# A change to a kernel

A Trainium2 kernel in Tile for eight cores. Each change is traced through the code before it is run; then its result is given, and at the end why.

## The inputs

From the reference program:

~~~python
kernel_name = 'mk_adj_resnorm_d2_adj_512_022de6'
def setup_float32(seed: int = 0):
    np.random.seed(seed)
    _w = jnp.asarray
    def _rec_inputs():
        import jax
        import jax.numpy as jnp
        _gk = jax.random.key(0)
        x = -0.0002928 + 1 * jax.random.normal(jax.random.fold_in(_gk, 1), (32, 512, 512), jnp.float32)
        _w = (1.0 + jnp.arange(512, dtype=jnp.float32)) ** -0.5
        _w = _w / _w.mean()
        _pij = jnp.clip(0.03125 * _w[:, None] * _w[None, :], 0.0, 1.0)
        _a = jax.random.uniform(jax.random.fold_in(_gk, 2), (512, 512)) < _pij
        _a = jnp.logical_or(_a, jnp.eye(512, dtype=bool))
        _af = _a.astype(jnp.float32)
        adj = _af
        return x, adj
    x, adj = _rec_inputs()
    def _L0_gnn_setup():
        import jax, jax.numpy as jnp
        import numpy as np
        B, N, D = (4, 2048, 512)
        H, HD = (8, 64)
        key = jax.random.key(0)
        ks = jax.random.split(key, 6)
        x = jax.random.normal(ks[0], (B, N, D), dtype=jnp.float32)
        adj = (jax.random.uniform(ks[1], (N, N)) < 0.1).astype(jnp.float32)
        adj = jnp.maximum(adj, jnp.eye(N, dtype=jnp.float32))
        s = 0.02
        Wq = jax.random.normal(ks[2], (D, H * HD), dtype=jnp.float32) * s
        Wk = jax.random.normal(ks[3], (D, H * HD), dtype=jnp.float32) * s
        Wv = jax.random.normal(ks[4], (D, H * HD), dtype=jnp.float32) * s
        bq = jnp.zeros((H * HD,), dtype=jnp.float32)
        bk = jnp.zeros((H * HD,), dtype=jnp.float32)
        bv = jnp.zeros((H * HD,), dtype=jnp.float32)
        return {'x': x, 'adj': adj, 'Wq': Wq, 'bq': bq, 'Wk': Wk, 'bk': bk, 'Wv': Wv, 'bv': bv}
    _L0_gnn_all = _L0_gnn_setup()
    _L0_gnn_in = {k: v for k, v in _L0_gnn_all.items() if k in ('Wq', 'bq', 'Wk', 'bk', 'Wv', 'bv', )}
    del _L0_gnn_all
    def _L1_gnn_setup():
        import jax, jax.numpy as jnp
        import numpy as np
        B, N, F_IN, F_OUT = (16, 2048, 512, 512)
        key = jax.random.key(0)
        k1, k2, k3 = jax.random.split(key, 3)
        x = jax.random.normal(k1, (B, N, F_IN), dtype=jnp.float32)
        adj = jax.random.uniform(k2, (N, N), dtype=jnp.float32)
        bound = np.sqrt(6.0 / F_OUT)
        weight = jax.random.uniform(k3, (F_IN, F_OUT), dtype=jnp.float32, minval=-bound, maxval=bound)
        bias = jnp.zeros((F_OUT,), dtype=jnp.float32)
        return {'x': x, 'adj': adj, 'weight': weight, 'bias': bias}
    _L1_gnn_all = _L1_gnn_setup()
    _L1_gnn_in = {k: v for k, v in _L1_gnn_all.items() if k in ('weight', 'bias', )}
    del _L1_gnn_all
    return {
        "x": x,
        "adj": adj,
        "L0_gnn_Wq": _L0_gnn_in["Wq"],
        "L0_gnn_bq": _L0_gnn_in["bq"],
        "L0_gnn_Wk": _L0_gnn_in["Wk"],
        "L0_gnn_bk": _L0_gnn_in["bk"],
        "L0_gnn_Wv": _L0_gnn_in["Wv"],
        "L0_gnn_bv": _L0_gnn_in["bv"],
        "L1_gnn_weight": _L1_gnn_in["weight"],
        "L1_gnn_bias": _L1_gnn_in["bias"],
    }
def setup_inputs():
    return {k: jnp.asarray(v).astype(jnp.bfloat16) for k, v in setup_float32(0).items()}
~~~

## The kernel

This version passes the check below.

~~~python
import concourse.bass as bass
import concourse.tile as tile
from concourse import mybir
from concourse.libnrt import get_dma_mask_from_physical, logical_to_physical_core_id, PhysicalAddress
from concourse.masks import make_identity
BF = mybir.dt.bfloat16
F32 = mybir.dt.float32
ALU = mybir.AluOpType
ACTF = mybir.ActivationFunctionType
ET = mybir.EngineType
NB = 4
NT = 4
NC = 4
H = 8
HD = 64
def input_shard_spec():
    return {"x": (("core_a", "core_b", "hbm"), None, None)}
def rank0_route(arm):
    lead = arm.logical - arm.logical % 8
    phys = logical_to_physical_core_id(lead, arm.node_id_4)
    pa = PhysicalAddress.from_phys(phys, node_id=arm.node_id_4)
    return phys, pa
def kernel(tc, ins, outs):
    nc = tc.nc
    out = outs[0]
    x, adj = ins["x"], ins["adj"]
    groups = [list(range(8))]
    from contextlib import ExitStack
    with ExitStack() as st:
        const = st.enter_context(tc.sbuf_pool(name="const", bufs=1))
        io = st.enter_context(tc.sbuf_pool(name="io", bufs=2))
        work = st.enter_context(tc.sbuf_pool(name="work", bufs=2))
        pp = st.enter_context(tc.sbuf_pool(name="pp", bufs=6))
        small = st.enter_context(tc.sbuf_pool(name="small", bufs=8))
        ps_s = st.enter_context(tc.psum_pool(name="ps_s", bufs=2))
        ps_o = st.enter_context(tc.psum_pool(name="ps_o", bufs=2))
        ps_p = st.enter_context(tc.psum_pool(name="ps_p", bufs=2))
        dram = st.enter_context(tc.tile_pool(name="dram", bufs=1, space=bass.MemoryType.DRAM))
        ident = const.tile([128, 128], BF, name="ident")
        make_identity(nc, ident[:])
        xs = []
        for b in range(NB):
            xt = const.tile([128, NT, 512], BF, name=f"x{b}")
            xs.append(xt)
        def load_x(b, eng):
            eng.dma_start(out=xs[b][:], in_=x[b].rearrange("(p t) c -> p t c", t=NT))
        wt = {}
        def load_w(name, eng):
            t = const.tile([128, NC, 512], BF, name=name)
            eng.dma_start(out=t[:], in_=ins[name].rearrange("(k p) o -> p k o", p=128))
            wt[name] = t
        adj_sb = const.tile([128, NT, 512], BF, name="adj_sb")
        bqk = const.tile([128, 2, NC], BF, name="bqk")
        bqk_f = const.tile([128, 2, NC], F32, name="bqk_f")
        bv_b = const.tile([128, 512], BF, name="bv_b")
        bg_b = const.tile([128, 512], BF, name="bg_b")
        load_x(0, nc.sync)
        load_w("L0_gnn_Wq", nc.scalar)
        load_w("L0_gnn_Wk", nc.sync)
        load_w("L0_gnn_Wv", nc.scalar)
        nc.sync.dma_start(out=adj_sb[:], in_=adj.rearrange("(p t) m -> p t m", t=NT))
        nc.gpsimd.dma_start(out=bqk[:, 0, :], in_=ins["L0_gnn_bq"].rearrange("(k p) -> p k", p=128))
        nc.gpsimd.dma_start(out=bqk[:, 1, :], in_=ins["L0_gnn_bk"].rearrange("(k p) -> p k", p=128))
        nc.gpsimd.dma_start(out=bv_b[:], in_=ins["L0_gnn_bv"][:].partition_broadcast(128))
        nc.gpsimd.dma_start(out=bg_b[:], in_=ins["L1_gnn_bias"][:].partition_broadcast(128))
        load_w("L1_gnn_weight", nc.sync)
        load_x(1, nc.scalar)
        load_x(2, nc.sync)
        load_x(3, nc.sync)
        nc.vector.tensor_copy(bqk_f[:], bqk[:])
        maskT = const.tile([128, NT, 512], BF, name="maskT")
        anT = const.tile([128, NT, 512], BF, name="anT")
        mhalf = const.tile([128, NT], F32, name="mhalf")
        nc.vector.memset(mhalf[:], -0.5)
        deg = const.tile([128, NT], F32, name="deg")
        dinv = const.tile([128, NT], F32, name="dinv")
        dpos = const.tile([128, NT], F32, name="dpos")
        diag = const.tile([128, NT, 128], BF, name="diag")
        def prep_adj():
            nc.vector.tensor_reduce(out=deg[:], in_=adj_sb[:], axis=mybir.AxisListType.X, op=ALU.add)
            nc.vector.tensor_scalar(out=dpos[:], in0=deg[:], scalar1=0.0, scalar2=None, op0=ALU.is_gt)
            nc.vector.tensor_scalar(out=dinv[:], in0=deg[:], scalar1=1e-30, scalar2=None, op0=ALU.max)
            nc.gpsimd.tensor_tensor(out=dinv[:], in0=dinv[:], in1=mhalf[:], op=ALU.pow)
            nc.vector.tensor_tensor(out=dinv[:], in0=dinv[:], in1=dpos[:], op=ALU.mult)
            for t in range(NT):
                nc.gpsimd.tensor_scalar(out=diag[:, t, :], in0=ident[:], scalar1=dinv[:, t:t + 1], scalar2=None, op0=ALU.mult)
            for m in range(NT):
                pt = ps_p.tile([128, 512], BF, name="ptT", tag="p")
                for t in range(NT):
                    src = adj_sb[:, t, :].rearrange("p (q m) -> p m q", m=NT)[:, m, :]
                    nc.tensor.transpose(pt[:, t * 128:(t + 1) * 128], src, ident[:])
                nc.vector.tensor_scalar(out=maskT[:, m, :], in0=pt[:], scalar1=0.0, scalar2=None, op0=ALU.not_equal)
            for m in range(NT):
                pt = ps_p.tile([128, 512], F32, name="ptA", tag="p")
                for t in range(NT):
                    src = adj_sb[:, t, :].rearrange("p (q m) -> p m q", m=NT)[:, m, :]
                    nc.tensor.matmul(pt[:, t * 128:(t + 1) * 128], src, diag[:, t, :], start=True, stop=True)
                nc.vector.tensor_scalar(out=anT[:, m, :], in0=pt[:], scalar1=dinv[:, m:m + 1], scalar2=None, op0=ALU.mult)
        rz_all = const.tile([128, NB, 4, 2, 4], F32, name="rz_all")
        S = [dict() for _ in range(NB)]
        def make_proj(b):
            d = S[b]
            xb = xs[b]
            units = []
            def xT_unit(c):
                def f():
                    if c == 0:
                        d["xT"] = work.tile([128, NC, 512], BF, name="xT")
                    pt = ps_p.tile([128, 512], BF, name="ptx", tag="p")
                    for t in range(NT):
                        nc.tensor.transpose(pt[:, t * 128:(t + 1) * 128], xb[:, t, c * 128:(c + 1) * 128], ident[:])
                    nc.vector.tensor_copy(d["xT"][:, c, :], pt[:])
                return f
            def qk_unit(which, m):
                w = wt["L0_gnn_Wq" if which == 0 else "L0_gnn_Wk"]
                def f():
                    if which == 0 and m == 0:
                        d["qT"] = work.tile([128, NC, 512], BF, name="qT")
                        d["kT"] = work.tile([128, NC, 512], BF, name="kT")
                    dst = d["qT" if which == 0 else "kT"]
                    pt = ps_p.tile([128, 512], F32, name="ptq", tag="p")
                    for c in range(NC):
                        nc.tensor.matmul(pt[:], w[:, c, m * 128:(m + 1) * 128], d["xT"][:, c, :], start=(c == 0), stop=(c == NC - 1))
                    nc.scalar.activation(dst[:, m, :], pt[:], ACTF.Identity, bias=bqk_f[:, which, m:m + 1])
                return f
            def v_unit(t):
                def f():
                    if t == 0:
                        d["v"] = work.tile([128, NT, H, HD + 1], BF, name="v")
                        nc.gpsimd.memset(d["v"][:, :, :, HD:HD + 1], 1.0)
                    pt = ps_p.tile([128, 512], F32, name="ptv", tag="p")
                    for c in range(NC):
                        nc.tensor.matmul(pt[:], d["xT"][:, c, t * 128:(t + 1) * 128], wt["L0_gnn_Wv"][:, c, :], start=(c == 0), stop=(c == NC - 1))
                    nc.vector.tensor_tensor(out=d["v"][:, t, :, 0:HD], in0=pt[:].rearrange("p (h e) -> p h e", h=H),
                                            in1=bv_b[:].rearrange("p (h e) -> p h e", h=H), op=ALU.add)
                return f
            for c in range(NC):
                units.append(xT_unit(c))
            for m in range(NC):
                units.append(qk_unit(0, m))
                units.append(qk_unit(1, m))
            for t in range(NT):
                units.append(v_unit(t))
            return units
        def rstd_of(src, n=512):
            stats = small.tile([128, 6], F32, name="stats")
            nc.vector.bn_stats(out=stats[:], in_=src)
            mv = small.tile([128, 2], F32, name="mv")
            nc.vector.bn_aggr(out=mv[:], in_=stats[:])
            rs = small.tile([128, 1], F32, name="rs")
            nc.vector.tensor_scalar(out=rs[:], in0=mv[:, 1:2], scalar1=1e-5, scalar2=None, op0=ALU.add)
            nc.gpsimd.tensor_tensor(out=rs[:], in0=rs[:], in1=mhalf[:, 0:1], op=ALU.pow)
            return mv, rs
        def emit_s(b, pair, j):
            d = S[b]
            s = ps_s.tile([128, 2, 512], F32, name="s")
            for hh in range(2):
                lo = hh * 64
                nc.tensor.matmul(s[:, hh, :], d["kT"][lo:lo + 64, pair, j * 128:(j + 1) * 128],
                                 d["qT"][lo:lo + 64, pair, :], start=True, stop=True)
            p = pp.tile([128, 2, 512], BF, name="p")
            nc.scalar.activation(p[:], s[:], ACTF.Exp, scale=0.125)
            eng = nc.gpsimd if j == 1 else nc.vector
            eng.tensor_tensor(out=p[:], in0=p[:], in1=maskT[:, j:j + 1, :].to_broadcast([128, 2, 512]), op=ALU.mult)
            return p
        def emit_av(b, pair, j, p):
            d = S[b]
            if j == 0:
                d["o"] = [ps_o.tile([128, 2, 2, HD + 1], F32, name="o") for _ in range(2)]
            for half in range(2):
                for ib in range(2):
                    i = half * 2 + ib
                    for hh in range(2):
                        nc.tensor.matmul(d["o"][half][:, ib, hh, :], p[:, hh, i * 128:(i + 1) * 128],
                                         d["v"][:, j, 2 * pair + hh, :], start=(j == 0 and ib == 0 and hh == 0), stop=(j == NT - 1 and ib == 1 and hh == 1))
        def emit_norm(b, pair):
            d = S[b]
            if pair == 0:
                d["r"] = work.tile([128, NT, 512], BF, name="r")
            for half in range(2):
                o = d["o"][half]
                rz = rz_all[:, b, pair, half, :].rearrange("p (i h o) -> p i h o", i=2, h=2)
                nc.vector.reciprocal(rz, o[:, :, :, HD:HD + 1])
                dst = d["r"][:, 2 * half:2 * half + 2, pair * 128:(pair + 1) * 128].rearrange("p i (h e) -> p i h e", h=2)
                nc.vector.tensor_tensor(out=dst, in0=o[:, :, :, 0:HD], in1=rz.to_broadcast([128, 2, 2, HD]), op=ALU.mult)
        def make_gcn(b):
            d = S[b]
            units = []
            def ln1(t):
                def f():
                    if t == 0:
                        d["x1"] = work.tile([128, NT, 512], BF, name="x1")
                        d["x1b"] = work.tile([128, NT, 512], BF, name="x1b")
                    r = d["r"][:, t, :]
                    nc.gpsimd.tensor_tensor(out=r, in0=r, in1=xs[b][:, t, :], op=ALU.add)
                    mv, rs = rstd_of(r)
                    nc.vector.tensor_scalar(out=d["x1"][:, t, :], in0=r, scalar1=mv[:, 0:1], scalar2=rs[:],
                                            op0=ALU.subtract, op1=ALU.mult)
                    nc.gpsimd.tensor_tensor(out=d["x1b"][:, t, :], in0=d["x1"][:, t, :], in1=bg_b[:], op=ALU.add)
                return f
            def g1(k):
                def f():
                    if k == 0:
                        d["uT"] = work.tile([128, NC, 512], BF, name="uT")
                    pt = ps_p.tile([128, 512], F32, name="ptu", tag="p")
                    for m in range(NT):
                        nc.tensor.matmul(pt[:], d["x1"][:, m, k * 128:(k + 1) * 128], anT[:, m, :], start=(m == 0), stop=(m == NT - 1))
                    nc.scalar.copy(d["uT"][:, k, :], pt[:])
                return f
            def g2(t):
                def f():
                    if t == 0:
                        d["y"] = io.tile([128, NT, 512], BF, name="yout")
                    pt = ps_p.tile([128, 512], F32, name="pty", tag="p")
                    for k in range(NC):
                        nc.tensor.matmul(pt[:], d["uT"][:, k, t * 128:(t + 1) * 128], wt["L1_gnn_weight"][:, k, :], start=(k == 0), stop=(k == NC - 1))
                    y = work.tile([128, 512], BF, name="ytmp")
                    nc.vector.tensor_tensor(out=y[:], in0=pt[:], in1=d["x1b"][:, t, :], op=ALU.add)
                    mv, rs = rstd_of(y[:])
                    nc.vector.tensor_scalar(out=d["y"][:, t, :], in0=y[:], scalar1=mv[:, 0:1], scalar2=rs[:],
                                            op0=ALU.subtract, op1=ALU.mult)
                return f
            for t in range(NT):
                units.append(ln1(t))
            for k in range(NC):
                units.append(g1(k))
            for t in range(NT):
                units.append(g2(t))
            units.append(lambda: send(b))
            return units
        recv = [dram.tile([8, 128, NT * 512], BF, name=f"recv{b}") for b in range(NB)]
        coll = tc.collective(replica_groups=groups, shared_outs=[r[:] for r in recv], sems=NB)
        cc = coll.__enter__()
        def send(b):
            y = S[b]["y"]
            yf = y[:].rearrange("p t c -> p (t c)")
            for arm in tc.SwitchCoreId([ET.Pool, ET.SP], n=256):
                rank = arm.logical % 8
                phys0, pa0 = rank0_route(arm)
                mask = get_dma_mask_from_physical(int(arm) % 128, phys0)
                if rank == 0:
                    if b == 0:
                        cc.wait_entry_barrier(synchronizes=[])
                    nc.sync.dma_start(out=out[b].rearrange("(p t) c -> p (t c)", t=NT), in_=yf)
                    inc = 0
                    for r in range(1, 8):
                        ph = logical_to_physical_core_id(arm.logical + r, arm.node_id_4)
                        inc += get_dma_mask_from_physical(ph, phys0).bit_count()
                    cc.wait_inc(cc.sems[b], inc, acquire=[recv[b][:]])
                    for r in range(1, 8):
                        nc.sync.dma_start(out=out[r * NB + b].rearrange("(p t) c -> p (t c)", t=NT), in_=recv[b][r])
                else:
                    cc.remote_dma(recv[b][rank], yf, remote_sem=cc.sems[b], pid=pa0.pnc, routing_id=pa0.rid,
                                  dma_engine_mask=mask)
        for u in make_proj(0):
            u()
        prep_adj()
        steps = [(pair, j) for pair in range(4) for j in range(NT)]
        for b in range(NB):
            fill = []
            if b > 0:
                fill += make_gcn(b - 1)
            if b + 1 < NB:
                fill += make_proj(b + 1)
            n = len(steps)
            done = 0
            prev = None
            for k, (pair, j) in enumerate(steps):
                p = emit_s(b, pair, j)
                if prev is not None:
                    emit_av(b, *prev)
                    if prev[1] == NT - 1:
                        emit_norm(b, prev[0])
                prev = (pair, j, p)
                want = (k + 1) * len(fill) // n
                while done < want:
                    fill[done]()
                    done += 1
            emit_av(b, *prev)
            emit_norm(b, prev[0])
        for u in make_gcn(NB - 1):
            u()
        coll.__exit__(None, None, None)
~~~

## The check

Each version is built for the chip and then run in the instruction-level simulator with its race detector on. The run must end, and the outputs must be finite and agree with the reference within bounds. A version can fail by a data race, a semaphore race, a deadlock, NaN or inf, wrong values, a read of memory that it has not written, or a refusal by the build. The simulator fills memory that was never written with NaN and refuses most reads of bytes that still belong to an earlier tile. Tile gives a tile its slot at its first write; tiles of one tag take their slots in the order in which the code first writes them, while other ready work may be reordered; a deadlock over slots is found when the kernel is built.

## Change 1, to the kernel above

~~~diff
--- before.py
+++ after.py
@@ -36,47 +36,64 @@
         ps_o = st.enter_context(tc.psum_pool(name="ps_o", bufs=2))
         ps_p = st.enter_context(tc.psum_pool(name="ps_p", bufs=2))
         dram = st.enter_context(tc.tile_pool(name="dram", bufs=1, space=bass.MemoryType.DRAM))
-        ident = const.tile([128, 128], BF, name="ident")
-        make_identity(nc, ident[:])
-        xs = []
-        for b in range(NB):
-            xt = const.tile([128, NT, 512], BF, name=f"x{b}")
-            xs.append(xt)
-        def load_x(b, eng):
-            eng.dma_start(out=xs[b][:], in_=x[b].rearrange("(p t) c -> p t c", t=NT))
-        wt = {}
+        xs = [const.tile([128, NT, 512], BF, name=f"x{b}") for b in range(NB)]
+        def xr(b):
+            return x[b].rearrange("(p t) c -> p t c", t=NT)
+        wt = {n: const.tile([128, NC, 512], BF, name=n) for n in
+              ("L0_gnn_Wq", "L0_gnn_Wk", "L0_gnn_Wv", "L1_gnn_weight")}
         def load_w(name, eng):
-            t = const.tile([128, NC, 512], BF, name=name)
-            eng.dma_start(out=t[:], in_=ins[name].rearrange("(k p) o -> p k o", p=128))
-            wt[name] = t
+            eng.dma_start(out=wt[name][:], in_=ins[name].rearrange("(k p) o -> p k o", p=128))
         adj_sb = const.tile([128, NT, 512], BF, name="adj_sb")
         bqk = const.tile([128, 2, NC], BF, name="bqk")
         bqk_f = const.tile([128, 2, NC], F32, name="bqk_f")
         bv_b = const.tile([128, 512], BF, name="bv_b")
         bg_b = const.tile([128, 512], BF, name="bg_b")
-        load_x(0, nc.sync)
-        load_w("L0_gnn_Wq", nc.scalar)
-        load_w("L0_gnn_Wk", nc.sync)
-        load_w("L0_gnn_Wv", nc.scalar)
+        ident = const.tile([128, 128], BF, name="ident")
+        warm = const.tile([128, 512], BF, name="warm")
+        mhalf = const.tile([128, NT], F32, name="mhalf")
+        maskT = const.tile([128, NT, 512], BF, name="maskT")
+        anT = const.tile([128, NT, 512], BF, name="anT")
+        deg = const.tile([128, NT], F32, name="deg")
+        dinv = const.tile([128, NT], F32, name="dinv")
+        dpos = const.tile([128, NT], F32, name="dpos")
+        diag = const.tile([128, NT, 128], BF, name="diag")
+        rz_all = const.tile([128, NB, 4, 2, 4], F32, name="rz_all")
+        actw = const.tile([128, 1], F32, name="actw")
+        vs = []
+        for i in range(2):
+            v = const.tile([128, NT, H, HD + 1], BF, name=f"v{i}")
+            vs.append(v)
+        recv = [dram.tile([8, 128, NT * 512], BF, name=f"recv{b}") for b in range(NB)]
+        coll = tc.collective(replica_groups=groups, shared_outs=[r[:] for r in recv], sems=NB)
+        cc = coll.__enter__()
+        man = tc.manual_schedule(engines={ET.PE, ET.Activation, ET.DVE, ET.Pool, ET.SP})
+        man.__enter__()
+        nc.vector.memset(warm[:], 0.0)
+        nc.vector.memset(mhalf[:], -0.5)
+        nc.vector.memset(actw[:], 0.0)
+        nc.sync.dma_start(out=xs[0][:, 0:2, :], in_=xr(0)[:, 0:2, :])
+        nc.scalar.dma_start(out=xs[0][:, 2:4, :], in_=xr(0)[:, 2:4, :])
+        load_w("L0_gnn_Wq", nc.sync)
+        load_w("L0_gnn_Wk", nc.scalar)
+        make_identity(nc, ident[:])
         nc.sync.dma_start(out=adj_sb[:], in_=adj.rearrange("(p t) m -> p t m", t=NT))
         nc.gpsimd.dma_start(out=bqk[:, 0, :], in_=ins["L0_gnn_bq"].rearrange("(k p) -> p k", p=128))
         nc.gpsimd.dma_start(out=bqk[:, 1, :], in_=ins["L0_gnn_bk"].rearrange("(k p) -> p k", p=128))
         nc.gpsimd.dma_start(out=bv_b[:], in_=ins["L0_gnn_bv"][:].partition_broadcast(128))
         nc.gpsimd.dma_start(out=bg_b[:], in_=ins["L1_gnn_bias"][:].partition_broadcast(128))
+        for i in range(2):
+            nc.gpsimd.memset(vs[i][:, :, :, HD:HD + 1], 1.0)
+        load_w("L0_gnn_Wv", nc.scalar)
+        nc.scalar.activation(actw[:], actw[:], ACTF.Exp)
+        nc.sync.dma_start(out=xs[1][:], in_=xr(1))
         load_w("L1_gnn_weight", nc.sync)
-        load_x(1, nc.scalar)
-        load_x(2, nc.sync)
-        load_x(3, nc.sync)
-        nc.vector.tensor_copy(bqk_f[:], bqk[:])
-        maskT = const.tile([128, NT, 512], BF, name="maskT")
-        anT = const.tile([128, NT, 512], BF, name="anT")
-        mhalf = const.tile([128, NT], F32, name="mhalf")
-        nc.vector.memset(mhalf[:], -0.5)
-        deg = const.tile([128, NT], F32, name="deg")
-        dinv = const.tile([128, NT], F32, name="dinv")
-        dpos = const.tile([128, NT], F32, name="dpos")
-        diag = const.tile([128, NT, 128], BF, name="diag")
-        def prep_adj():
+        nc.sync.dma_start(out=xs[2][:], in_=xr(2))
+        nc.sync.dma_start(out=xs[3][:], in_=xr(3))
+        pw = ps_p.tile([128, 512], F32, name="pw", tag="p")
+        for i in range(6):
+            nc.tensor.matmul(pw[:], warm[:, 0:128], warm[:], start=True, stop=True)
+        S = [dict() for _ in range(NB)]
+        def adj_stats():
             nc.vector.tensor_reduce(out=deg[:], in_=adj_sb[:], axis=mybir.AxisListType.X, op=ALU.add)
             nc.vector.tensor_scalar(out=dpos[:], in0=deg[:], scalar1=0.0, scalar2=None, op0=ALU.is_gt)
             nc.vector.tensor_scalar(out=dinv[:], in0=deg[:], scalar1=1e-30, scalar2=None, op0=ALU.max)
@@ -84,65 +101,50 @@
             nc.vector.tensor_tensor(out=dinv[:], in0=dinv[:], in1=dpos[:], op=ALU.mult)
             for t in range(NT):
                 nc.gpsimd.tensor_scalar(out=diag[:, t, :], in0=ident[:], scalar1=dinv[:, t:t + 1], scalar2=None, op0=ALU.mult)
-            for m in range(NT):
-                pt = ps_p.tile([128, 512], BF, name="ptT", tag="p")
-                for t in range(NT):
-                    src = adj_sb[:, t, :].rearrange("p (q m) -> p m q", m=NT)[:, m, :]
-                    nc.tensor.transpose(pt[:, t * 128:(t + 1) * 128], src, ident[:])
-                nc.vector.tensor_scalar(out=maskT[:, m, :], in0=pt[:], scalar1=0.0, scalar2=None, op0=ALU.not_equal)
-            for m in range(NT):
-                pt = ps_p.tile([128, 512], F32, name="ptA", tag="p")
-                for t in range(NT):
-                    src = adj_sb[:, t, :].rearrange("p (q m) -> p m q", m=NT)[:, m, :]
-                    nc.tensor.matmul(pt[:, t * 128:(t + 1) * 128], src, diag[:, t, :], start=True, stop=True)
-                nc.vector.tensor_scalar(out=anT[:, m, :], in0=pt[:], scalar1=dinv[:, m:m + 1], scalar2=None, op0=ALU.mult)
-        rz_all = const.tile([128, NB, 4, 2, 4], F32, name="rz_all")
-        S = [dict() for _ in range(NB)]
-        def make_proj(b):
-            d = S[b]
-            xb = xs[b]
-            units = []
-            def xT_unit(c):
-                def f():
-                    if c == 0:
-                        d["xT"] = work.tile([128, NC, 512], BF, name="xT")
-                    pt = ps_p.tile([128, 512], BF, name="ptx", tag="p")
-                    for t in range(NT):
-                        nc.tensor.transpose(pt[:, t * 128:(t + 1) * 128], xb[:, t, c * 128:(c + 1) * 128], ident[:])
-                    nc.vector.tensor_copy(d["xT"][:, c, :], pt[:])
-                return f
-            def qk_unit(which, m):
-                w = wt["L0_gnn_Wq" if which == 0 else "L0_gnn_Wk"]
-                def f():
-                    if which == 0 and m == 0:
-                        d["qT"] = work.tile([128, NC, 512], BF, name="qT")
-                        d["kT"] = work.tile([128, NC, 512], BF, name="kT")
-                    dst = d["qT" if which == 0 else "kT"]
-                    pt = ps_p.tile([128, 512], F32, name="ptq", tag="p")
-                    for c in range(NC):
-                        nc.tensor.matmul(pt[:], w[:, c, m * 128:(m + 1) * 128], d["xT"][:, c, :], start=(c == 0), stop=(c == NC - 1))
-                    nc.scalar.activation(dst[:, m, :], pt[:], ACTF.Identity, bias=bqk_f[:, which, m:m + 1])
-                return f
-            def v_unit(t):
-                def f():
-                    if t == 0:
-                        d["v"] = work.tile([128, NT, H, HD + 1], BF, name="v")
-                        nc.gpsimd.memset(d["v"][:, :, :, HD:HD + 1], 1.0)
-                    pt = ps_p.tile([128, 512], F32, name="ptv", tag="p")
-                    for c in range(NC):
-                        nc.tensor.matmul(pt[:], d["xT"][:, c, t * 128:(t + 1) * 128], wt["L0_gnn_Wv"][:, c, :], start=(c == 0), stop=(c == NC - 1))
-                    nc.vector.tensor_tensor(out=d["v"][:, t, :, 0:HD], in0=pt[:].rearrange("p (h e) -> p h e", h=H),
-                                            in1=bv_b[:].rearrange("p (h e) -> p h e", h=H), op=ALU.add)
-                return f
+        def adj_src(t, m):
+            return adj_sb[:, t, :].rearrange("p (q m) -> p m q", m=NT)[:, m, :]
+        def mask_unit(m):
+            pt = ps_p.tile([128, 512], BF, name="ptT", tag="p")
+            for t in range(NT):
+                nc.tensor.transpose(pt[:, t * 128:(t + 1) * 128], adj_src(t, m), ident[:])
+            nc.vector.tensor_scalar(out=maskT[:, m, :], in0=pt[:], scalar1=0.0, scalar2=None, op0=ALU.not_equal)
+        def an_unit(m):
+            pt = ps_p.tile([128, 512], F32, name="ptA", tag="p")
+            for t in range(NT):
+                nc.tensor.matmul(pt[:, t * 128:(t + 1) * 128], adj_src(t, m), diag[:, t, :], start=True, stop=True)
+            nc.vector.tensor_scalar(out=anT[:, m, :], in0=pt[:], scalar1=dinv[:, m:m + 1], scalar2=None, op0=ALU.mult)
+        def xT_unit(b, c2):
+            d = S[b]
+            if c2 == 0:
+                d["xT"] = work.tile([128, NC, 512], BF, name="xT")
+            pt = ps_p.tile([128, 2, 512], BF, name="ptx", tag="p")
+            for t in range(NT):
+                for c in range(2):
+                    nc.tensor.transpose(pt[:, c, t * 128:(t + 1) * 128], xs[b][:, t, (2 * c2 + c) * 128:(2 * c2 + c + 1) * 128], ident[:])
+            if b == 0 and c2 == 0:
+                nc.scalar.copy(d["xT"][:, 0:2, :], pt[:])
+            else:
+                nc.vector.tensor_copy(d["xT"][:, 2 * c2:2 * c2 + 2, :], pt[:])
+        def qk_unit(b, which, m):
+            d = S[b]
+            w = wt["L0_gnn_Wq" if which == 0 else "L0_gnn_Wk"]
+            if which == 0 and m == 0:
+                d["qT"] = work.tile([128, NC, 512], BF, name="qT")
+                d["kT"] = work.tile([128, NC, 512], BF, name="kT")
+            dst = d["qT" if which == 0 else "kT"]
+            pt = ps_p.tile([128, 512], F32, name="ptq", tag="p")
             for c in range(NC):
-                units.append(xT_unit(c))
-            for m in range(NC):
-                units.append(qk_unit(0, m))
-                units.append(qk_unit(1, m))
-            for t in range(NT):
-                units.append(v_unit(t))
-            return units
-        def rstd_of(src, n=512):
+                nc.tensor.matmul(pt[:], w[:, c, m * 128:(m + 1) * 128], d["xT"][:, c, :], start=(c == 0), stop=(c == NC - 1))
+            nc.scalar.activation(dst[:, m, :], pt[:], ACTF.Identity, bias=bqk_f[:, which, m:m + 1])
+        def v_unit(b, t):
+            d = S[b]
+            d["v"] = vs[b % 2]
+            pt = ps_p.tile([128, 512], F32, name="ptv", tag="p")
+            for c in range(NC):
+                nc.tensor.matmul(pt[:], d["xT"][:, c, t * 128:(t + 1) * 128], wt["L0_gnn_Wv"][:, c, :], start=(c == 0), stop=(c == NC - 1))
+            nc.vector.tensor_tensor(out=d["v"][:, t, :, 0:HD], in0=pt[:].rearrange("p (h e) -> p h e", h=H),
+                                    in1=bv_b[:].rearrange("p (h e) -> p h e", h=H), op=ALU.add)
+        def row_stats(src):
             stats = small.tile([128, 6], F32, name="stats")
             nc.vector.bn_stats(out=stats[:], in_=src)
             mv = small.tile([128, 2], F32, name="mv")
@@ -151,7 +153,11 @@
             nc.vector.tensor_scalar(out=rs[:], in0=mv[:, 1:2], scalar1=1e-5, scalar2=None, op0=ALU.add)
             nc.gpsimd.tensor_tensor(out=rs[:], in0=rs[:], in1=mhalf[:, 0:1], op=ALU.pow)
             return mv, rs
-        def emit_s(b, pair, j):
+        def normalise(dst, src, mv, rs):
+            nc.vector.tensor_scalar(out=dst, in0=src, scalar1=mv[:, 0:1], scalar2=rs[:], op0=ALU.subtract, op1=ALU.mult)
+        def emit_s(k):
+            b, r = divmod(k, 16)
+            pair, j = divmod(r, NT)
             d = S[b]
             s = ps_s.tile([128, 2, 512], F32, name="s")
             for hh in range(2):
@@ -160,11 +166,18 @@
                                  d["qT"][lo:lo + 64, pair, :], start=True, stop=True)
             p = pp.tile([128, 2, 512], BF, name="p")
             nc.scalar.activation(p[:], s[:], ACTF.Exp, scale=0.125)
+            d[("p", r)] = p
+        def emit_mask(k):
+            b, r = divmod(k, 16)
+            j = r % NT
+            p = S[b][("p", r)]
             eng = nc.gpsimd if j == 1 else nc.vector
             eng.tensor_tensor(out=p[:], in0=p[:], in1=maskT[:, j:j + 1, :].to_broadcast([128, 2, 512]), op=ALU.mult)
-            return p
-        def emit_av(b, pair, j, p):
-            d = S[b]
+        def emit_av(k):
+            b, r = divmod(k, 16)
+            pair, j = divmod(r, NT)
+            d = S[b]
+            p = d.pop(("p", r))
             if j == 0:
                 d["o"] = [ps_o.tile([128, 2, 2, HD + 1], F32, name="o") for _ in range(2)]
             for half in range(2):
@@ -172,65 +185,54 @@
                     i = half * 2 + ib
                     for hh in range(2):
                         nc.tensor.matmul(d["o"][half][:, ib, hh, :], p[:, hh, i * 128:(i + 1) * 128],
-                                         d["v"][:, j, 2 * pair + hh, :], start=(j == 0 and ib == 0 and hh == 0), stop=(j == NT - 1 and ib == 1 and hh == 1))
-        def emit_norm(b, pair):
-            d = S[b]
-            if pair == 0:
-                d["r"] = work.tile([128, NT, 512], BF, name="r")
-            for half in range(2):
-                o = d["o"][half]
-                rz = rz_all[:, b, pair, half, :].rearrange("p (i h o) -> p i h o", i=2, h=2)
-                nc.vector.reciprocal(rz, o[:, :, :, HD:HD + 1])
-                dst = d["r"][:, 2 * half:2 * half + 2, pair * 128:(pair + 1) * 128].rearrange("p i (h e) -> p i h e", h=2)
-                nc.vector.tensor_tensor(out=dst, in0=o[:, :, :, 0:HD], in1=rz.to_broadcast([128, 2, 2, HD]), op=ALU.mult)
-        def make_gcn(b):
-            d = S[b]
-            units = []
-            def ln1(t):
-                def f():
-                    if t == 0:
-                        d["x1"] = work.tile([128, NT, 512], BF, name="x1")
-                        d["x1b"] = work.tile([128, NT, 512], BF, name="x1b")
-                    r = d["r"][:, t, :]
-                    nc.gpsimd.tensor_tensor(out=r, in0=r, in1=xs[b][:, t, :], op=ALU.add)
-                    mv, rs = rstd_of(r)
-                    nc.vector.tensor_scalar(out=d["x1"][:, t, :], in0=r, scalar1=mv[:, 0:1], scalar2=rs[:],
-                                            op0=ALU.subtract, op1=ALU.mult)
-                    nc.gpsimd.tensor_tensor(out=d["x1b"][:, t, :], in0=d["x1"][:, t, :], in1=bg_b[:], op=ALU.add)
-                return f
-            def g1(k):
-                def f():
-                    if k == 0:
-                        d["uT"] = work.tile([128, NC, 512], BF, name="uT")
-                    pt = ps_p.tile([128, 512], F32, name="ptu", tag="p")
-                    for m in range(NT):
-                        nc.tensor.matmul(pt[:], d["x1"][:, m, k * 128:(k + 1) * 128], anT[:, m, :], start=(m == 0), stop=(m == NT - 1))
-                    nc.scalar.copy(d["uT"][:, k, :], pt[:])
-                return f
-            def g2(t):
-                def f():
-                    if t == 0:
-                        d["y"] = io.tile([128, NT, 512], BF, name="yout")
-                    pt = ps_p.tile([128, 512], F32, name="pty", tag="p")
-                    for k in range(NC):
-                        nc.tensor.matmul(pt[:], d["uT"][:, k, t * 128:(t + 1) * 128], wt["L1_gnn_weight"][:, k, :], start=(k == 0), stop=(k == NC - 1))
-                    y = work.tile([128, 512], BF, name="ytmp")
-                    nc.vector.tensor_tensor(out=y[:], in0=pt[:], in1=d["x1b"][:, t, :], op=ALU.add)
-                    mv, rs = rstd_of(y[:])
-                    nc.vector.tensor_scalar(out=d["y"][:, t, :], in0=y[:], scalar1=mv[:, 0:1], scalar2=rs[:],
-                                            op0=ALU.subtract, op1=ALU.mult)
-                return f
-            for t in range(NT):
-                units.append(ln1(t))
+                                         d["v"][:, j, 2 * pair + hh, :],
+                                         start=(j == 0 and ib == 0 and hh == 0), stop=(j == NT - 1 and ib == 1 and hh == 1))
+            if j == NT - 1:
+                if pair == 0:
+                    d["r"] = work.tile([128, NT, 512], BF, name="r")
+                for half in range(2):
+                    o = d["o"][half]
+                    rz = rz_all[:, b, pair, half, :].rearrange("p (i h o) -> p i h o", i=2, h=2)
+                    nc.vector.reciprocal(rz, o[:, :, :, HD:HD + 1])
+                    dst = d["r"][:, 2 * half:2 * half + 2, pair * 128:(pair + 1) * 128].rearrange("p i (h e) -> p i h e", h=2)
+                    nc.vector.tensor_tensor(out=dst, in0=o[:, :, :, 0:HD], in1=rz.to_broadcast([128, 2, 2, HD]), op=ALU.mult)
+        def ln1_add(b, t):
+            d = S[b]
+            if t == 0:
+                d["x1"] = work.tile([128, NT, 512], BF, name="x1")
+                d["x1b"] = work.tile([128, NT, 512], BF, name="x1b")
+            r = d["r"][:, t, :]
+            nc.gpsimd.tensor_tensor(out=r, in0=r, in1=xs[b][:, t, :], op=ALU.add)
+        def ln1_stats(b, t):
+            d = S[b]
+            d[("ln", t)] = row_stats(d["r"][:, t, :])
+        def ln1_norm(b, t):
+            d = S[b]
+            mv, rs = d.pop(("ln", t))
+            normalise(d["x1"][:, t, :], d["r"][:, t, :], mv, rs)
+            nc.gpsimd.tensor_tensor(out=d["x1b"][:, t, :], in0=d["x1"][:, t, :], in1=bg_b[:], op=ALU.add)
+        def g1(b, k):
+            d = S[b]
+            if k == 0:
+                d["uT"] = work.tile([128, NC, 512], BF, name="uT")
+            pt = ps_p.tile([128, 512], F32, name="ptu", tag="p")
+            for m in range(NT):
+                nc.tensor.matmul(pt[:], d["x1"][:, m, k * 128:(k + 1) * 128], anT[:, m, :], start=(m == 0), stop=(m == NT - 1))
+            nc.scalar.copy(d["uT"][:, k, :], pt[:])
+        def g2(b, t):
+            d = S[b]
+            if t == 0:
+                d["y"] = io.tile([128, NT, 512], BF, name="yout")
+            pt = ps_p.tile([128, 512], F32, name="pty", tag="p")
             for k in range(NC):
-                units.append(g1(k))
-            for t in range(NT):
-                units.append(g2(t))
-            units.append(lambda: send(b))
-            return units
-        recv = [dram.tile([8, 128, NT * 512], BF, name=f"recv{b}") for b in range(NB)]
-        coll = tc.collective(replica_groups=groups, shared_outs=[r[:] for r in recv], sems=NB)
-        cc = coll.__enter__()
+                nc.tensor.matmul(pt[:], d["uT"][:, k, t * 128:(t + 1) * 128], wt["L1_gnn_weight"][:, k, :], start=(k == 0), stop=(k == NC - 1))
+            y = work.tile([128, 512], BF, name="ytmp", bufs=4)
+            nc.vector.tensor_tensor(out=y[:], in0=pt[:], in1=d["x1b"][:, t, :], op=ALU.add)
+            d[("y", t)] = (y, *row_stats(y[:]))
+        def ln2_norm(b, t):
+            d = S[b]
+            y, mv, rs = d.pop(("y", t))
+            normalise(d["y"][:, t, :], y[:], mv, rs)
         def send(b):
             y = S[b]["y"]
             yf = y[:].rearrange("p t c -> p (t c)")
@@ -252,32 +254,92 @@
                 else:
                     cc.remote_dma(recv[b][rank], yf, remote_sem=cc.sems[b], pid=pa0.pnc, routing_id=pa0.rid,
                                   dma_engine_mask=mask)
-        for u in make_proj(0):
+        LAG = 3
+        NS = 16 * NB
+        from functools import partial as P
+        ext = {}
+        def at(slot, f):
+            ext.setdefault(slot, []).append(f)
+        units = {k: [] for k in range(NS)}
+        def spread(lst, lo, hi):
+            n = hi - lo
+            for i, u in enumerate(lst):
+                units[lo + i * n // len(lst)].append(u)
+        def proj(b):
+            u = [P(xT_unit, b, 0), P(xT_unit, b, 1), P(qk_unit, b, 0, 0), P(qk_unit, b, 1, 0)]
+            u += [P(v_unit, b, t) for t in range(NT)]
+            for m in range(1, NC):
+                u += [P(qk_unit, b, 0, m), P(qk_unit, b, 1, m)]
+            return u
+        def gcn1(b):
+            return [P(g1, b, k) for k in range(NC)]
+        def gcn2(b):
+            return [P(g2, b, t) for t in range(NT)]
+        xT_unit(0, 0)
+        xT_unit(0, 1)
+        nc.vector.tensor_copy(bqk_f[:], bqk[:])
+        for w in range(2):
+            qk_unit(0, w, 0)
+        mask_unit(0)
+        mask_unit(1)
+        spread([P(v_unit, 0, 0), P(mask_unit, 2), P(v_unit, 0, 1), P(mask_unit, 3), P(v_unit, 0, 2), P(v_unit, 0, 3), P(qk_unit, 0, 0, 1), P(qk_unit, 0, 1, 1)], 0, 4)
+        at(4, adj_stats)
+        spread([P(qk_unit, 0, 0, 2), P(qk_unit, 0, 1, 2), P(qk_unit, 0, 0, 3), P(qk_unit, 0, 1, 3)] + proj(1)
+               + [P(an_unit, m) for m in range(4)], 4, 16)
+        spread(proj(2), 16, 26)
+        spread(gcn1(0) + gcn2(0), 26, 32)
+        spread(proj(3), 32, 43)
+        spread(gcn1(1), 43, 48)
+        spread(gcn2(1), 48, 53)
+        spread(gcn1(2) + gcn2(2), 53, 64)
+        for b in range(NB - 1):
+            e = 16 * (b + 1) + LAG
+            for t in range(NT):
+                at(e + t // 2, P(ln1_add, b, t))
+                at(e + 1 + t, P(ln1_stats, b, t))
+                at(e + 2 + t, P(ln1_norm, b, t))
+        pend = []
+        def run_unit(u):
             u()
-        prep_adj()
-        steps = [(pair, j) for pair in range(4) for j in range(NT)]
-        for b in range(NB):
-            fill = []
-            if b > 0:
-                fill += make_gcn(b - 1)
-            if b + 1 < NB:
-                fill += make_proj(b + 1)
-            n = len(steps)
-            done = 0
-            prev = None
-            for k, (pair, j) in enumerate(steps):
-                p = emit_s(b, pair, j)
-                if prev is not None:
-                    emit_av(b, *prev)
-                    if prev[1] == NT - 1:
-                        emit_norm(b, prev[0])
-                prev = (pair, j, p)
-                want = (k + 1) * len(fill) // n
-                while done < want:
-                    fill[done]()
-                    done += 1
-            emit_av(b, *prev)
-            emit_norm(b, prev[0])
-        for u in make_gcn(NB - 1):
+            if u.func is g2:
+                pend.append((P(ln2_norm, *u.args)))
+                if u.args[1] == NT - 1:
+                    pend.append(P(send, u.args[0]))
+        for k in range(NS + LAG):
+            if k < NS:
+                emit_s(k)
+            if 1 <= k <= NS:
+                emit_mask(k - 1)
+            old, pend[:] = pend[:], []
+            us = units.get(k, [])
+            h = (len(us) + 1) // 2
+            for u in us[:h]:
+                run_unit(u)
+            if k >= LAG:
+                emit_av(k - LAG)
+            for u in us[h:]:
+                run_unit(u)
+            for f in ext.get(k, []):
+                f()
+            for f in old:
+                f()
+        for f in pend:
+            f()
+        b = NB - 1
+        for t in range(NT):
+            ln1_add(b, t)
+        for t in range(NT):
+            ln1_stats(b, t)
+            if t:
+                ln1_norm(b, t - 1)
+        ln1_norm(b, NT - 1)
+        for u in gcn1(b):
             u()
+        for u in gcn2(b):
+            u()
+            if u.args[1]:
+                ln2_norm(b, u.args[1] - 1)
+        ln2_norm(b, NT - 1)
+        send(b)
+        man.__exit__(None, None, None)
         coll.__exit__(None, None, None)
~~~

### Trace

**Step 1. The hunks in order.**
- Setup: `xs`, `wt`, constants and `recv` are declared up front. `warm`, `actw` and `vs` (two const tiles replacing the work tag `v`) are new. The collective is entered early, and `tc.manual_schedule` covers PE, Activation, DVE, Pool and SP. Loads are reordered and a warm-up tile `pw` takes tag `p`.
- `prep_adj` is split into `adj_stats`, `mask_unit` and `an_unit`.
- `xT_unit` handles two column blocks per PSUM tile `[128, 2, 512]` BF, tag `p`. `v_unit` writes `vs[b % 2]`.
- `emit_s`, `emit_mask` and `emit_av` take a global index `k`. `p` is kept in `d[("p", r)]`.
- LN1 is split into `ln1_add`, `ln1_stats` and `ln1_norm`. LN2 normalisation is deferred, and `ytmp` gets `bufs=4`.
- The driver: `spread` and `at` place units in slots 0..66, with `LAG = 3`.

**Step 2. Preamble reads and writers.** `warm`, `mhalf` and `actw` are memset before use. `xs[0]` arrives in two halves that together cover t 0..3. Column HD of both `vs` tiles is memset to 1.0 on Pool, and `v_unit` writes only `0:HD`, so the ones survive reuse. `bqk_f` is copied before the first `qk_unit`. `pw` is written by six `start=True` matmuls and read by nobody; its slot can go back after the last of them.

**Step 3. PSUM.** `ptx` is 2*512*2 = 2048 bytes, one bank. Banks: `ps_s` 2*2, `ps_o` 2*1 (1040 bytes padded), `ps_p` 2, which totals 8. The scalar copy out for `b == 0 and c2 == 0` covers `0:2`, the matching blocks.

**Step 4. Batch 0 placement.** The first spread has 8 units over 4 slots, so unit i goes to slot i//2: slot 0 has v0 and mask2, slot 1 v1 and mask3, slot 2 v2 and v3, slot 3 the two m=1 projections. `emit_mask(2)` runs at k=3 and `emit_mask(3)` at k=4, after their masks. `emit_av(0)` runs at k=3, after v0. `emit_s(4)` opens pair 1 at k=4, after slot 3.

The next list has 4+14+4 = 22 units over 12 slots. Indices 0..3 fall in slots 4, 4, 5, 5, so pairs 2 and 3 are ready for k=8 and k=12. `an_unit` indices 18..21 fall at 4+18*12//22 = 13 through 15, and `adj_stats` ran at the end of slot 4. Order holds.

**Step 5. Does `vs` reuse overwrite live values?** `proj(2)` is 14 units over slots 16..25. v index 4 goes to 16+40//14 = 18. Slot 18 holds two units, so h=1: the projection, then `emit_av(15)`, then `v_unit(2, 0)`. Every batch-0 read of `vs[0]` therefore precedes the overwrite in code. `proj(3)` has its first v at 32+44//14 = 35, after `emit_av(31)` at 34. Tile's tracked WAR dependencies order those pairs.

**Step 6. Rings under fixed order: can a write wait for a release that comes later?**
- `pp`: `emit_s(k)` reuses p(k-6), whose last read was at iteration k-3.
- `qT` and `kT` for b=2 are first written at slots 17 and 18, after `emit_s(15)`. For b=3 they come at 33 and 34, after `emit_s(31)`.
- `o`: `emit_av` with j=3 emits the norm before the next j=0.
- `ytmp`: batch 0's g2 falls at 29, 29, 30, 31, with norms one slot later, so at most 3 are live of 4.
- `small`: far fewer than 8 are live.
- `r` for b=2 is first written at k=38; batch 0's last `ln1_norm` is at 24.

No cycle appears here.

**Step 7. Is `x1` complete before `g1` reads it?** The writer of `x1` is only `normalise(d["x1"][:, t, :], ...)` inside `ln1_norm`, placed by `at(e + 2 + t, P(ln1_norm, b, t))` with `e = 16 * (b + 1) + LAG`. The reader is `nc.tensor.matmul(pt[:], d["x1"][:, m, k * 128:(k + 1) * 128], ...)` for all m in 0..3.
- b=0: e=19, norms in slots 21..24. `spread(gcn1(0) + gcn2(0), 26, 32)` starts at 26. Complete.
- b=1: e=35, norms in 37..40. `spread(gcn1(1), 43, 48)` starts at 43. Complete.
- b=2: e=51, norms in 53, 54, 55, 56. `spread(gcn1(2) + gcn2(2), 53, 64)` has 8 units over 11 slots: g1 at 53+0=53, 53+11//8=54, 53+22//8=55, 53+33//8=57; g2 from 58.

Inside slot 53, `us` is the single `g1(2, 0)`, h=1, so it runs in the first loop, before `emit_av(50)`. The line `for f in ext.get(k, []): f()` comes after. Thus `g1(2, 0)` is issued before `ln1_norm(2, 0)`, the first write of this `x1` tile. The tile was only declared, in `ln1_add(2, 0)` at slot 51, which writes `r` and not `x1`.

**Step 8. Following it.** `g1(2, 0)` reads four t-blocks of an `x1` tile with no writer at all at that point. A slot is given at first write, so the read precedes even that. `g1(2, 1)` at 54 has only block t=0, `g1(2, 2)` at 55 has t=0 and t=1, and only `g1(2, 3)` at 57 has all four. Dependencies follow traced order, so nothing turns these into reads after a later write; they would be seen as reads before it. The tag has two buffers, and the candidate bytes belonged to batch 0's `x1`. So the access is to memory this tile never wrote, or to another tile's bytes.

Could manual scheduling move the matmul later? The printed lines only fix engine order, and a later move would still have to break the traced read-then-write order.

**Step 9. Remaining places.** `x1b` for b=2 is written by 56 and read by g2 from 58. The tail for b=3 runs all `ln1_norm` before `gcn1`, then alternates g2 with the previous `ln2_norm`, then `send`. In the loop, `pend` puts `ln2_norm(b, 3)` ahead of `send(b)`. `send`'s body is unchanged, and how the manual schedule treats its switch is not shown. SBUF growth is a few KiB, far from the limit.

**Step 10. Weighing.** The single certain fault is the read of batch 2's `x1` at slots 53 to 55, ahead of its writes; it occurs on every schedule that keeps code order. The expected failure is a read of unwritten or formerly owned memory, reported at trace or in simulation. Stale finite values giving wrong results, or a builder refusal in another form, are less likely.

Verdict before the run: it reads memory that it has not written, or goes out of bounds (chance of passing: 4 in 100).

### Result

The version read memory that it had not written, or went out of bounds.

~~~text
concourse.bass_interp.WorkerFailure: Worker process crashed during simulation: 2 (exit code 1)
Worker 2 raised RuntimeError: Attempt to read data for sbuf tensor x1_2203 (id: 163) accessed memory that's potentially conflicting with
- x1_763 (line 202, id: 62)
~~~

## Trying a fix

Steps 7 and 8 found it. Worker 2 reads x1_2203, batch 2's tile, while its slot still belongs to batch 0's x1_763. The repair must place g1 after slot 56, where the last ln1_norm(2, t) runs; the bounds of the other two batches already do.

~~~diff
--- before.py
+++ after.py
@@ -292,5 +292,5 @@
         spread(gcn1(1), 43, 48)
         spread(gcn2(1), 48, 53)
-        spread(gcn1(2) + gcn2(2), 53, 64)
+        spread(gcn1(2) + gcn2(2), 57, 64)
         for b in range(NB - 1):
             e = 16 * (b + 1) + LAG
~~~

Eight units over seven slots put g1 at 57, 57, 58, 59 and g2 at 60 to 63, so all four norms, in slots 53 to 56, come first. The deferred norm and send(2) fall in slot 64, inside the 67 iterations. At most two ytmp tiles are live of four. The remaining risk is a fault hidden later: the tail, or the sends under the manual schedule. That risk looks modest. Chance of passing: 86 in 100.

The patched version passed the check.

The run confirms that the new bounds close the fault; the patched version was not run on a chip. It cures the order. "The repair must place g1 after slot 56" is too strong: norms packed into earlier slots with a smaller shift of `g1` would do too. That `x1_763` is batch 0's tile is inferred from the two buffers. Given up: slots 53 to 56 hold no units, so `g1` no longer interleaves with batch 2's norms.

## Why change 1 failed

A dependency follows the order in which the code issues accesses, so a read issued before its producer does not wait for it. Before the change, `make_gcn` appended every `ln1(t)` ahead of every `g1(k)` in one list run in order. A run on a chip would go wrong too (inferred, not run): nothing makes the matmul wait for the norms, and batch 2 would use stale bytes.

The trace in hindsight. The forecast was right, and step 7 decided it; its slot numbers and its order within a slot hold on a recount. Step 8's view that manual scheduling could not move the matmul later rested on builder behaviour that is not printed; the failure agrees with it. Step 9 left open how the manual schedule treats the switch in `send`; the patched version keeps both and passes, which settles that for the check. The trace named no second fault, and the run showed none.

To carry over. When units are placed in numbered slots by hand, list for each tile the slot of every writer and of every reader, with the blocks that each touches, and compare them batch by batch, including the order within a slot; here two batches were safe and the third was not.
